# A change to a kernel

A Trainium2 kernel in raw Bass. Each change is traced through the code before it is run; then its result is given, and at the end why.

## The inputs

From the reference program:

~~~python
kernel_name = 'mk_xattn_seq_d2_seqx_r4_7c990b'
~~~

The reference program's inputs, by name, type and shape:

~~~text
x: float32 [8, 256, 512]
ctx_2048: float32 [8, 256, 512]
L0_xattn_theta_w: float32 [128, 256]
L0_xattn_theta_b: float32 [128]
L0_xattn_phi_w: float32 [128, 256]
L0_xattn_phi_b: float32 [128]
L0_xattn_g_w: float32 [128, 256]
L0_xattn_g_b: float32 [128]
L0_xattn_w_w: float32 [256, 128]
L0_xattn_w_b: float32 [256]
L0_xattn_bn_gamma: float32 [256]
L0_xattn_bn_beta: float32 [256]
L0_xattn_bn_mean: float32 [256]
L0_xattn_bn_var: float32 [256]
L1_xattn_ln1_scale: float32 [512]
L1_xattn_ln1_offset: float32 [512]
L1_xattn_wq1: float32 [512, 2048]
L1_xattn_bq1: float32 [2048]
L1_xattn_wk1: float32 [512, 2048]
L1_xattn_bk1: float32 [2048]
L1_xattn_wv1: float32 [512, 2048]
L1_xattn_bv1: float32 [2048]
L1_xattn_wo1: float32 [2048, 512]
L1_xattn_bo1: float32 [512]
L1_xattn_bias_k1: float32 [1, 1, 16, 128]
L1_xattn_bias_v1: float32 [1, 1, 16, 128]
L1_xattn_ln2_scale: float32 [512]
L1_xattn_ln2_offset: float32 [512]
L1_xattn_wq2: float32 [512, 2048]
L1_xattn_bq2: float32 [2048]
L1_xattn_wk2: float32 [512, 2048]
L1_xattn_bk2: float32 [2048]
L1_xattn_wv2: float32 [512, 2048]
L1_xattn_bv2: float32 [2048]
L1_xattn_wo2: float32 [2048, 512]
L1_xattn_bo2: float32 [512]
L1_xattn_bias_k2: float32 [1, 1, 16, 128]
L1_xattn_bias_v2: float32 [1, 1, 16, 128]
L1_xattn_ln_mlp_scale: float32 [512]
L1_xattn_ln_mlp_offset: float32 [512]
L1_xattn_w_fc1: float32 [512, 2048]
L1_xattn_b_fc1: float32 [2048]
L1_xattn_w_fc2: float32 [2048, 512]
L1_xattn_b_fc2: float32 [512]
~~~

## The kernel

This version passes the check below. Parts that the changes do not touch are left out, as marked.

~~~python
from contextlib import ExitStack
import numpy as np
import concourse.bass as bass
from concourse import mybir
F32 = mybir.dt.float32
F32R = mybir.dt.float32r
ALU = mybir.AluOpType
ACT = mybir.ActivationFunctionType
AX = mybir.AxisListType
B, TOK, D = 8, 256, 512
CI = 128
H, K, F = 16, 128, 2048
P = 128
EPS = 1e-5
HALVES = 2
HB = B // HALVES
TILES = HB * TOK // P
CH = D // P
LAYERS = 2
BODIES = H // 2
MBODIES = F // 256
HBODIES = LAYERS * BODIES
STREAM = HBODIES + MBODIES
SCALE = float(1.0 / np.sqrt(np.float32(K)))
# ... lines 25 to 66 stand in the diff
TO_V, TO_A = ("cT", "pg"), ("th", "M", "y", "wy")
def l0_units():
    units = [("pg", 0, 0), ("pg", 0, 1), ("th", 0, 0)]
    turns = [("cT", p, c) for p in range(2) for c in range(CH)]
    for b in range(HB):
        nxt = b + 1 < HB
        units += [("M", b, 0), turns.pop(0)]
        units += [("pg", b + 1, 0), ("pg", b + 1, 1)] if nxt else []
        units += [("y", b, 0), turns.pop(0)]
        units += [("th", b + 1, 0)] if nxt else []
        units += [("wy", b, 0), ("wy", b, 1)]
    return units
L0 = l0_units()
assert len(L0) == ZUNITS and ZUNITS % RING == 0
def l0_taken(c, by):
    return sum(u[0] in by for u in L0[:c + 1])
def bass_xattn(nc, x_in, ctx_in, thw, thb, pgw, pgb, www, bncol, wa, wk, wv, wb, hcol, vrow,
               lncol, f1col, orow, out):
    ctx = ExitStack()
    with ctx:
        def sb(name, shape, dt=F32):
            return ctx.enter_context(nc.sbuf_tensor(name, [P, *shape], dt))
        def pair(name, shape):
            return sb(name + "_hi", shape, F32R), sb(name + "_lo", shape, F32R)
        def sem(name):
            return ctx.enter_context(nc.semaphore(name))
# ... lines 93 to 113 left out
        aff = sb("aff", [2, 512])
# ... lines 115 to 119 left out
        ident = sb("ident", [P])
        hc = sb("hc", [4, 34])
        bkx = pair("bkx", [34])
        lnc = sb("lnc", [2, 3 * CH])
# ... lines 124 to 149 left out
        U = ctx.enter_context(nc.psum_tensor("U", [P, RING, 512], F32))
        S = ctx.enter_context(nc.psum_tensor("S", [P, 2, 512], F32))
        T = ctx.enter_context(nc.psum_tensor("T", [P, 2, 256], F32))
# ... lines 153 to 162 left out
        z_unit, z_free_v, z_free_a, z_hi, z_x = (sem("z_" + s) for s in ("unit", "free_v", "free_a", "hi", "x"))
        pro_unit, pro_hi, pro_v32, pro_free = (sem("pro_" + s) for s in ("unit", "hi", "v32", "free"))
        ln_stats, ln_mv, ln_eps, ln_rstd, ln_z = (sem("ln_" + s) for s in ("stats", "mv", "eps", "rstd", "z"))
        ln_T, ln_affine, ln_hi, ln_h, ln_bias = (sem("ln_" + s) for s in ("T", "affine", "hi", "h", "bias"))
        brow_in, apart = sem("brow_in"), sem("apart")
        a_unit, a_free, a_hi, a_v32 = (sem("a_" + s) for s in ("unit", "free", "hi", "v32"))
        a_logit, a_T, a_pv = (sem("a_" + s) for s in ("logit", "T", "pv"))
        a_rawmax, a_max, a_exp, a_rcp, a_prob = (sem("a_" + s) for s in ("rawmax", "max", "exp", "rcp", "prob"))
        a_pthi, a_pt, a_ohi, a_o = (sem("a_" + s) for s in ("pthi", "pt", "ohi", "o"))
        m_unit, m_gelu, m_hi, m_act, m_free = (sem("m_" + s) for s in ("unit", "gelu", "hi", "act", "free"))
        block = ctx.enter_context(nc.Block())
        def bank(c):
            return U[:, c % RING, :]
        def qslot(part, h):
            return qT[part][:, h, :]
        def kview(part, p, h):
            return kT[part][:, p, h, :, 0:256]
        def vview(part, p, pair_of):
# ... lines 181 to 186 stand in the diff
        @block.sync
        def _(sp):
            def group(w, e):
                return w[bass.ds(e, 1)].rearrange("a p c n -> (a p) c n")
            def l0_inputs(half):
                for src, dst in ((pgw, wpg), (thw, wth), (www, www_s)):
                    sp.dma_start(dst[:], src).then_inc(l0_w, 16)
                sp.dma_start(pgb_s[:], pgb.partition_broadcast(P)).then_inc(l0_w, 16)
                for b in range(HB):
                    for src, dst, s in ((ctx_in, c0, l0_c), (x_in, x0, l0_x)):
                        sp.dma_start(dst[:, 2 * b:2 * b + 2, :],
                                     src[half * 2 + b // 2, 2 * (b % 2):2 * (b % 2) + 2].rearrange("t p n -> p t n")).then_inc(s[b], 16)
                    if (half, b) == (0, 0):
                        for dst, src in ((thb_s, thb), (bnc, bncol), (hc, hcol), (lnc, lncol), (f1c, f1col)):
                            sp.dma_start(dst[:], src).then_inc(consts_in, 16)
            def bias_row(l, row):
                sp.wait_ge(ln_bias, l * TILES + CR1)
# ... lines 204 to 211 stand in the diff
                sp.wait_ge(split["q"], E + 1)
                sp.dma_start(raw_vq[:], group(wv, e + 1)).then_inc(raw_in["v"], 16)
                sp.dma_start(raw_vb[:], vrow[bass.ds(e + 1, 1)].rearrange("a b n -> (a b) n").partition_broadcast(P)).then_inc(raw_in["v"], 16)
                sp.wait_ge(split["o"], E + 1 + CR1)
                sp.dma_start(raw_ok[:], group(wk, e + 1)).then_inc(raw_in["k"], 16)
# ... lines 217 to 223 stand in the diff
                    sp.dma_start(raw_vq[:], wv[0]).then_inc(raw_in["v"], 16)
                    sp.dma_start(raw_vb[:], vrow[0].partition_broadcast(P)).then_inc(raw_in["v"], 16)
# ... lines 226 to 232 stand in the diff
                    weights(half, layer, BODIES - 1)
                sp.wait_ge(split["k"], half * HBODIES + HBODIES + 1)
                with sp.Fori(HBODIES, STREAM) as e:
                    sp.wait_ge(split["o"], half * STREAM + e + CR1)
                    sp.dma_start(raw_ok[:], group(wb, e).rearrange("p c (a n) -> p (c a) n", n=256)).then_inc(raw_in["o"], 16)
                    sp.wait_ge(split["q"], half * STREAM + e + 1)
                    sp.dma_start(raw_vq[:], group(wa, e + 1)).then_inc(raw_in["q"], 16)
        @block.gpsimd
        def _(pool):
            pool.sem_inc(split["o"], CR1)
            pool.sem_inc(ln_bias, CR1)
            pool.memset(ident[:], 0.0).then_inc(ident_zero, 1)
            pool.memset(minus_half[:], -0.5).then_inc(ident_zero, 1)
            pool.wait_ge(ident_zero, 2)
            pool.affine_select(out=ident[:], in_=ident[:], compare_op=ALU.not_equal, fill=1.0, base=0,
# ... lines 248 to 250 left out
            def halve(hi_lo, raw, m, count, hi_count):
                wait_apart(pool, raw_in[m], count)
                pool.tensor_copy(hi_lo[0][:], raw if isinstance(raw, bass.AP) else raw[:]).then_inc(hi_part, 1)
                pool.wait_ge(hi_part, hi_count)
                return pool.tensor_tensor(hi_lo[1][:], raw if isinstance(raw, bass.AP) else raw[:], f(hi_lo[0][:]), ALU.subtract)
            def halve_v(done, hi_count):
                halve(wvs, raw_vq, "v", done * 32, hi_count)
# ... lines 258 to 262 left out
            HI_HALF = 4 * HBODIES + 2 * MBODIES
# ... lines 264 to 270 left out
                    pool.tensor_tensor(x[:, t, :], x[:, t, :], brow[:], ALU.add).then_inc(ln_bias, 1)
            def attention(half, layer, g, kind):
                e = layer * BODIES + g
                n = pool.snap(half * HBODIES + e)
# ... lines 275 to 294 stand in the diff
                m = pool.snap(half * MBODIES + g)
                E = pool.snap(half * STREAM + g + HBODIES)
# ... lines 297 to 303 stand in the diff
                    add_bias(half * 3 + 2, 1)
                pool.wait_ge(m_unit, m * MUNITS + UNITS_M[first].index(("f", 1, 1)) + 1 + CR1)
                halve(wqs, raw_vq, "q", E * 16 + 32, hi0 + 2).then_inc(split["q"], 1)
# ... lines 307 to 317 stand in the diff
        @block.tensor
        def _(pe):
            pe.sem_inc(a_unit, CR1)
            pe.sem_inc(m_unit, CR1)
# ... lines 322 to 329 left out
            def proj_half(c, w, h, src, p, s):
                for ch in (2 * s, 2 * s + 1):
                    mm = product(bank(c), parts(w, ch, slice(h * P, h * P + P)),
                                 parts(src, ch, slice(p * 512, p * 512 + 512)), ch == 0, ch == CH - 1)
                return mm
            def v_half(c, p, pair_of, s):
                t = p * 512 + (2 * pair_of + s) * P
                for ch in range(CH):
                    mm = product(bank(c)[:, s * 256:s * 256 + 256], parts(cT, ch, slice(t, t + P)),
                                 parts(wvs, ch, slice(0, 256)), ch == 0, ch == CH - 1)
                return mm
            def out_tile(c, p, t):
                for h in range(2):
                    mm = product(bank(c), parts(oT, p, h, slice(t * P, t * P + P)),
                                 parts(wos, h, slice(0, D)), h == 0, h == 1)
                return mm
            def l0(half):
                pe.wait_ge(m_free, half * (8 * MBODIES) + CR4)
                pe.wait_ge(l0_w, half * 64 + 64)
                seen = set()
                for c, (kind, b, part) in enumerate(L0):
# ... lines 351 to 355 left out
                    if c >= RING:
                        by = TO_V if L0[c - RING][0] in TO_V else TO_A
                        free, per = (z_free_v, l0_taken(ZUNITS, TO_V)) if by is TO_V else (z_free_a, l0_taken(ZUNITS, TO_A))
                        pe.wait_ge(free, half * per + l0_taken(c - RING, by))
                    nv, na = l0_taken(ZUNITS, TO_V), l0_taken(ZUNITS, TO_A)
                    o = bank(c)
                    if kind == "cT":
                        for t in range(4):
                            mm = pe.transpose(o[:, t * P:t * P + P], c0[:, 4 * b + t, part * P:part * P + P], ident[:])
                    elif kind == "pg":
                        for i in range(2):
                            ch = 2 * part + i
                            for tt in range(2):
                                mm = pe.matmul(o[:, i * 256:i * 256 + 256], c0[:, 2 * b + tt, ch * P:ch * P + P],
                                               wpg[:, tt, :], start=tt == 0, stop=tt == 1)
                    elif kind == "th":
                        for tt in range(2):
                            mm = pe.matmul(o, wth[:, tt, :], x0[:, 2 * b + tt, :], start=tt == 0, stop=tt == 1)
                    elif kind == "M":
                        pe.wait_ge(z_free_v, half * nv + l0_taken(L0.index(("pg", b, 1)), TO_V))
                        for ch in range(CH):
                            mm = pe.matmul(o[:, 0:P], pg[:, ch, 0:P], pg[:, ch, P:2 * P], start=ch == 0, stop=ch == CH - 1)
                    elif kind == "y":
                        pe.wait_ge(z_free_a, half * na + l0_taken(L0.index(("M", b, 0)), TO_A))
                        mm = pe.matmul(o, msb[:], th[:], start=True, stop=True)
                    else:
                        if part == 0:
                            pe.wait_ge(z_free_a, half * na + l0_taken(L0.index(("y", b, 0)), TO_A))
                        mm = pe.matmul(o, www_s[:, part * P:part * P + P], y[:], start=True, stop=True)
                    mm.then_inc(z_unit, 1)
            def prologue(half):
                pe.wait_ge(split["k"], half * HBODIES + 1)
                pe.wait_ge(split["v"], half * HBODIES + 1)
                for c in range(4):
                    pe.wait_ge(ln_affine, half * 24 + c + 1)
                    for s in range(2):
                        mm = proj_half(c, wks, c, cT, 0, s) if c < 2 else v_half(c, 0, c - 2, s)
                    mm.then_inc(pro_unit, 1)
            def norm(l, p, c, free, count):
                pe.wait_ge(ln_z, l * TILES + 4 * p + 4)
                for ch in range(CH):
                    pe.wait_ge(free, count - 3 + ch)
                    for t in range(4):
                        mm = pe.transpose(bank(c + ch)[:, t * P:t * P + P], z[:, t, ch * P:ch * P + P], ident[:])
                    mm.then_inc(ln_T, 1)
# ... lines 401 to 414 stand in the diff
                            pe.wait_ge(ln_affine, turned)
                    if c == 0 and s == 0:
                        pe.wait_ge(split["q"], E + 1)
                        if kind == FIRST:
                            pe.wait_ge(ln_h, l * 8 + 4 + CR2)
                    if (what, p, i, s, kind) == ("q", 1, 0, 0, FIRST):
                        pe.wait_ge(ln_h, l * 8 + 8 + CR2)
                    if (what, i, s) == ("K", 0, 0):
                        pe.wait_ge(split["k"], n + 2)
                    if (what, i, s) == ("V", 0, 0):
                        pe.wait_ge(split["v"], n + 2)
                    if what == "q":
                        mm = proj_half(c, wqs, i, hT, p, s)
                    elif what in "kK":
                        mm = proj_half(c, wks, i, cT, p, s)
                    elif what in "vV":
                        mm = v_half(c, p, i, s)
                    else:
                        if (p, i) == (0, 0):
                            pe.wait_ge(split["o"], E + 1 + CR1)
                        if i in (0, 2):
                            pe.wait_ge(a_o, jb + 4 * p + (3 if i == 0 else 4) + CR1)
                        mm = out_tile(c, p, i)
                    if s == 1:
                        mm.then_inc(a_unit, 1)
# ... lines 440 to 446 stand in the diff
                        mm = product(S[:, qt, 0:258], parts(qT, h, slice(q0, q0 + P)), parts(kT, p, h, b), True, True)
                    mm.then_inc(a_logit, 1)
                def turn(j):
                    pe.wait_ge(a_prob, jb + j + 1)
                    pe.wait_ge(a_pt, jb + j + CR1)
                    for tt in range(2):
                        for qt in range(2):
                            mm = pe.transpose(T[:, tt, qt * P:qt * P + P],
                                              probs[:, j % 2, qt, tt * P:tt * P + P], ident[:])
                    mm.then_inc(a_T, 1)
                def values(j):
                    p, h, b = item(j)
                    pe.wait_ge(a_pt, jb + j + 1 + CR1)
                    pe.wait_ge(a_o, jb + j + CR1)
                    for tt in range(2):
                        mm = product(O[:, 0:256], parts(v, p, 2 * b + tt, slice(h * P, h * P + P)),
                                     parts(PT, tt), tt == 0, tt == 1)
                    mm.then_inc(a_pv, 1)
                c_next, turned = 0, {}
                for what, *a in steps(kind):
                    if what == "U":
                        unit(*a, turned.get(a[0]))
                        c_next = a[0] + 1
                    elif what == "L":
                        logits(*a)
                    elif what == "T":
                        turn(*a)
                    elif what == "P":
                        values(*a)
                    else:
                        p = a[0]
# ... lines 478 to 485 stand in the diff
                units = UNITS_M[first]
                l = half * 3 + 2
# ... lines 488 to 494 stand in the diff
                    if b_what == "w":
                        done = sum(u[0] == "w" for u in units[:c - RING + 1]) if c >= RING else c - 3
# ... lines 497 to 503 stand in the diff
                        if first:
                            pe.wait_ge(ln_h, l * 8 + 4 * p + 4 + CR2)
                        for s in range(2):
                            mm = proj_half(c, wqs, i, hT, p, s)
                        mm.then_inc(m_unit, 1)
                    else:
                        if (p, i) == (0, 0):
                            pe.wait_ge(split["o"], E + 1 + CR1)
# ... lines 512 to 522 stand in the diff
                        mm = pe.transpose(bank(2 + ch)[:, t * P:t * P + P], z[:, t, ch * P:ch * P + P], ident[:])
                    mm.then_inc(ln_T, 1)
            pe.wait_ge(ident_ready, 1)
            with pe.Fori(0, HALVES) as half:
                l0(half)
# ... lines 528 to 538 stand in the diff
        @block.scalar
        def _(act):
            act.sem_inc(a_exp, CR1)
            act.sem_inc(stored, CR1)
            act.wait_ge(consts_in, 16 * 5)
            act.activation(bkx[0][:], hc[:, 2, :], ACT.Copy).then_inc(bk_hi, 1)
            ZU_A, ZU_V = l0_taken(ZUNITS, TO_A), l0_taken(ZUNITS, TO_V)
            def l0(half):
                for c, (kind, b, part) in enumerate(L0):
                    o = bank(c)
                    if kind == "pg":
                        continue
                    act.wait_ge(z_unit, half * ZUNITS + c + 1)
                    if kind == "cT":
                        act.activation(cT[0][:, part, b * 512:b * 512 + 512], o, ACT.Copy).then_inc(z_hi, 1)
                    elif kind == "th":
                        act.activation(th[:], o, ACT.Identity, bias=thb_s[:, 0:1]).then_inc(z_free_a, 1)
                    elif kind == "M":
                        act.activation(msb[:], o[:, 0:P], ACT.Copy, scale=1.0 / D).then_inc(z_free_a, 1)
                    elif kind == "y":
                        act.activation(y[:], o, ACT.Copy).then_inc(z_free_a, 1)
                    else:
# ... lines 561 to 564 left out
                        act.activation(tmp[:, part, :], o, ACT.Identity, bias=bns[:, 1, part:part + 1],
                                       scale=bns[:, 0, part:part + 1]).then_inc(z_free_a, 1)
            def kv_hi(c, p, h, waits, b, count, hi, v32, col):
                if h < 2:
                    act.wait_ge(waits, count)
                    act.activation(kview(0, p, h), two(bank(c)), ACT.Identity, bias=col).then_inc(hi, 1)
                else:
                    act.wait_ge(v32, b)
                    act.activation(vview(0, p, h - 2), two(tmp[:, h - 2, :]), ACT.Copy).then_inc(hi, 1)
            def norm(l, li, p, c):
                for ch in range(CH):
                    k = 4 * p + ch
                    wait_apart(act, ln_T, l * 8 + k + 1)
                    wait_apart(act, ln_h, l * 8 + k - 1 + CR2)
                    act.activation(aff[:, k % 2, :], bank(c + ch), ACT.Identity, bias=lnc[:, 1, bass.ds(li * CH + ch, 1)],
                                   scale=lnc[:, 0, bass.ds(li * CH + ch, 1)]).then_inc(ln_affine, 1)
# ... lines 581 to 592 stand in the diff
                                       bias=hc[:, 0, bass.ds(head + i, 1)]).then_inc(a_hi, 1)
                    elif what in "kK":
                        wait_apart(act, a_unit, ub + c + 1 + CR1)
# ... lines 596 to 602 stand in the diff
                    act.wait_ge(a_T, jb + j - 1 + CR2)
                    for qt in range(2):
                        ins = act.activation(probs[:, j % 2, qt, 0:257], S[:, qt, 0:257], ACT.Exp,
                                             bias=nm[:, j % 2, qt:qt + 1], scale=SCALE,
                                             accum_out=sums[:, j % 2, qt:qt + 1])
                    ins.then_inc(a_exp, 1)
                def turned_hi(j):
                    act.wait_ge(a_T, jb + j + 1 + CR2)
                    act.wait_ge(a_pv, jb + j + CR1)
                    act.activation(PT[0][:], T[:], ACT.Copy).then_inc(a_pthi, 1)
                def o_hi(j):
                    p, h, b = item(j)
                    wait_apart(act, a_pv, jb + j + 1 + CR1)
                    act.activation(oT[0][:, p, h, b * 256:b * 256 + 256], O[:, 0:256], ACT.Identity,
                                   bias=hc[:, 3, bass.ds(head + h, 1)]).then_inc(a_ohi, 1)
                c_next = 0
                for what, *a in steps(kind):
                    if what == "U":
                        c_next = a[0] + 1
                        if a[1] == 1:
                            unit_hi(a[0])
                    elif what == "L":
                        if a[0] == 0:
                            softmax(0)
                    elif what == "T":
                        turned_hi(*a)
                        if a[0] + 1 < ITEMS:
                            softmax(a[0] + 1)
                    elif what == "P":
                        o_hi(*a)
                    elif kind == FIRST:
                        norm(half * 3 + layer, layer, a[0], c_next)
                    else:
                        norm(half * 3 + layer + 1, layer + 1, a[0], c_next)
            def mlp(half, g, first):
                m = half * MBODIES + g
                done = 0
                for c, (what, p, i) in enumerate(UNITS_M[first]):
                    if first and c == 2:
                        norm(half * 3 + 2, 2, 1, 2)
                    if what == "f":
                        wait_apart(act, m_unit, m * MUNITS + c + 1 + CR1)
                        wait_apart(act, m_act, m * 4 + done - 1 + CR2)
                        act.activation(tmp[:, i, :], bank(c), ACT.Gelu,
                                       bias=f1c[:, bass.ds(g * 2 + i, 1)]).then_inc(m_gelu, 1)
                        done += 1
            with act.Fori(0, HALVES) as half:
                l0(half)
                norm(half * 3, 0, 0, 0)
# ... lines 652 to 662 stand in the diff
                act.wait_ge(m_free, half * (8 * MBODIES) + 8 * MBODIES + CR4)
                for p in range(2):
                    act.dma_start(out[bass.ds(half * 2 + p, 1)].rearrange("a t p n -> p (a t) n"),
                                  x[:, 4 * p:4 * p + 4, :]).then_inc(stored, 16)
            act.wait_ge(stored, HALVES * 32 + CR1)
        @block.vector
        def _(dve):
            for s, k in ((m_free, CR4), (a_free, CR4), (z_x, CR2), (ln_h, CR2), (a_pt, CR1), (a_o, CR1), (m_act, CR2)):
# ... lines 671 to 683 left out
            def tile_stats(t):
                dve.bn_stats(stats[:, t % 4, :], x[:, t, :]).then_inc(ln_stats, 1)
# ... lines 686 to 691 left out
            def normalise(l, p):
                dve.wait_ge(ln_rstd, l * 2 + p + 1)
                for t in range(4):
                    dve.tensor_scalar(z[:, t, :], x[:, 4 * p + t, :], mv[:, t, 0:1], rstd[:, t:t + 1],
                                      ALU.subtract, ALU.mult).then_inc(ln_z, 1)
# ... lines 697 to 721 left out
            def k_lo(c, p, h, hi, hi_count, col, bk_col):
# ... lines 723 to 725 left out
                dve.wait_ge(hi, hi_count)
                return dve.scalar_tensor_tensor(out=kview(1, p, h), in0=two(bank(c)), scalar=col,
                                                in1=f(kview(0, p, h)), op0=ALU.add, op1=ALU.subtract)
            def v_lo(c, p, i, v32, v_count, hi, hi_count):
                dve.tensor_tensor(two(tmp[:, i, :]), two(bank(c)), vb[:].unsqueeze(1).to_broadcast([P, 2, 256]),
                                  ALU.add).then_inc(v32, 1)
                dve.wait_ge(v32, v_count)
                dve.wait_ge(hi, hi_count)
                return dve.tensor_tensor(vview(1, p, i), two(tmp[:, i, :]), f(vview(0, p, i)), ALU.subtract)
            def prologue(half):
                dve.wait_ge(z_x, half * TILES + TILES + CR2)
                for c in range(4):
                    dve.wait_ge(pro_unit, half * 4 + c + 1)
                    if c < 2:
                        ins = k_lo(c, 0, c, pro_hi, half * 4 + c + 1, hc[:, 1, c:c + 1], lambda t, c=c: t[:, c:c + 1])
                    else:
                        ins = v_lo(c, 0, c - 2, pro_v32, half * 2 + c - 1, pro_hi, half * 4 + c + 1)
                    ins.then_inc(pro_free, 1)
            def spread(l, p):
                for ch in range(CH):
                    k = p * CH + ch
                    to = slice(p * 512, p * 512 + 512)
                    dve.wait_ge(ln_affine, l * 8 + k + 1)
                    dve.tensor_copy(hT[0][:, ch, to], aff[:, k % 2, :]).then_inc(ln_hi, 1)
                    dve.wait_ge(ln_hi, l * 8 + k + 1)
                    dve.tensor_tensor(hT[1][:, ch, to], aff[:, k % 2, :], f(hT[0][:, ch, to]), ALU.subtract).then_inc(ln_h, 1)
# ... lines 752 to 766 stand in the diff
                                                       in1=f(qslot(0, i)), op0=ALU.add, op1=ALU.subtract)
                    elif what in "kK":
                        at = head + i + 2 * (what == "K")
                        dve.wait_ge(a_unit, ub + c + 1 + CR1)
                        ins = k_lo(c, p, i, a_hi, hi_count, hc[:, 1, bass.ds(at, 1)], lambda t: t[:, bass.ds(at, 1)])
                    elif what in "vV":
# ... lines 773 to 779 stand in the diff
                        t = 4 * p + i
                        dve.wait_ge(a_unit, ub + c + 1 + CR1)
                        ins = dve.tensor_tensor(x[:, t, :], x[:, t, :], bank(c), ALU.add)
                    ins.then_inc(a_free, 1)
# ... lines 784 to 788 left out
                def divide(j):
# ... lines 790 to 793 left out
                    for qt in range(2):
                        ins = dve.tensor_scalar(probs[:, r, qt, 0:256], probs[:, r, qt, 0:256], rs[:, r, qt:qt + 1], None, ALU.mult)
                    ins.then_inc(a_prob, 1)
                def turned_lo(j):
                    dve.wait_ge(a_pthi, jb + j + 1)
                    dve.tensor_tensor(PT[1][:], T[:], f(PT[0][:]), ALU.subtract).then_inc(a_pt, 1)
                def o_lo(j):
# ... lines 801 to 803 left out
                    dve.scalar_tensor_tensor(out=oT[1][:, p, h, to], in0=O[:, 0:256], scalar=hc[:, 3, bass.ds(head + h, 1)],
                                             in1=f(oT[0][:, p, h, to]), op0=ALU.add, op1=ALU.subtract).then_inc(a_o, 1)
                if kind == FIRST:
                    dve.wait_ge(z_x, half * TILES + TILES + CR2)
                    dve.wait_ge(a_free, ub + CR4)
                    moments(l, 1)
                for what, *a in steps(kind):
                    if what == "U":
# ... lines 812 to 828 stand in the diff
                        turned_lo(*a)
                        if a[0] + 1 < ITEMS:
                            divide(a[0] + 1)
                    elif what == "P":
                        o_lo(*a)
                    else:
                        spread(l if kind == FIRST else l + 1, a[0])
            def mlp(half, g, first):
                m = half * MBODIES + g
# ... lines 838 to 844 stand in the diff
                    if first and c == 2:
                        spread(l, 1)
                    if what == "f":
                        fs += 1
# ... lines 849 to 852 left out
                    else:
                        if first and i == 0:
                            dve.wait_ge(ln_bias, l * 8 + 4 * p + 4 + CR1)
                        t = 4 * p + i
                        dve.wait_ge(m_unit, m * MUNITS + c + 1 + CR1)
                        dve.tensor_tensor(x[:, t, :], x[:, t, :], bank(c), ALU.add).then_inc(m_free, 1)
            with dve.Fori(0, HALVES) as half:
# ... lines 860 to 870 stand in the diff
def _laid_out(i):
    a = {k.replace("L0_xattn_", "").replace("L1_xattn_", "L1"): np.ascontiguousarray(v) for k, v in i.items()}
    def col(vec):
        return vec.reshape(-1, P).T
# ... lines 875 to 877 left out
    def in_groups(w):
        return w.reshape(CH, P, -1, 256).transpose(2, 1, 0, 3)
# ... lines 880 to 885 left out
    vr = np.stack([np.concatenate([r.reshape(-1) for r in both(s)]).reshape(HBODIES, 256) for s in ("bv", "bias_v")], 1)
# ... lines 887 to 917 left out
~~~

## The check

Each version is built for the chip and then run in the instruction-level simulator with its race detector on. The run must end, and the outputs must be finite and agree with the reference within bounds. A version can fail by a data race, a semaphore race, a deadlock, NaN or inf, wrong values, a read of memory that it has not written, or a refusal by the build. The simulator fills memory that was never written with NaN and refuses most reads of bytes that still belong to an earlier tile. The race detector takes semaphore waits and drains, with what follows from them, as order. Queue order serves between TensorE's matmuls and transposes, except in the row-tile case below; on another engine it does not order a compute instruction's write after an earlier compute instruction's read, whatever the distance. It also counts as data races, when nothing orders them, two engines on one PSUM bank and 32-partition quadrant, reads included; two matmuls from different row tiles of one tiling mode into one bank and quadrant; and two Pool instructions in which different Q7 cores both read or both write the same 16 partitions, the cores being counted from each operand's start partition. A wait on an engine's compute instruction covers its earlier compute instructions. Most reads of SBUF or PSUM bytes last written under another tensor's name are refused, padding included.

## Change 1, to the kernel above

~~~diff
--- before.py
+++ after.py
@@ -25,42 +25,63 @@
 ITEMS = 8
 RING = 4
 CR4, CR2, CR1 = 4, 2, 1
+FIRST, MIDDLE, LAST, FINAL = range(4)
 UNITS_A = [("q", 0, 0), ("q", 0, 1), ("k", 1, 0), ("k", 1, 1), ("v", 1, 0), ("v", 1, 1), ("q", 1, 0), ("q", 1, 1),
            ("w", 0, 0), ("w", 0, 1), ("K", 0, 0), ("w", 0, 2), ("w", 0, 3), ("K", 0, 1), ("V", 0, 0), ("V", 0, 1),
            ("w", 1, 0), ("w", 1, 1), ("w", 1, 2), ("w", 1, 3)]
-UNITS = len(UNITS_A)
-UNIT = {u: c for c, u in enumerate(UNITS_A)}
-HI_UNITS = [c for c, u in enumerate(UNITS_A) if u[0] != "w"]
-V_UNITS = [c for c, u in enumerate(UNITS_A) if u[0] in "vV"]
+def units_of(kind):
+    return [u for u in UNITS_A if kind != FINAL or u[0] not in "KV"]
+def per_body(what, kind=MIDDLE):
+    return sum(u[0] in what for u in units_of(kind))
+def before(half, e, what):
+    return half * ((HBODIES - 1) * per_body(what) + per_body(what, FINAL)) + e * per_body(what)
+def nth(units, c, what):
+    return sum(u[0] in what for u in units[:c + 1])
+ALL, OPERANDS, VS = "qkvKVw", "qkvKV", "vV"
 UNITS_M = {first: [("f", 0, 0), ("f", 0, 1)] + rest for first, rest in (
     (True, [("w", 0, t) for t in range(4)] + [("f", 1, 0), ("f", 1, 1)] + [("w", 1, t) for t in range(4)]),
     (False, [("f", 1, 0), ("f", 1, 1)] + [("w", p, t) for p in range(2) for t in range(4)]))}
 MUNITS = 12
-FIRST, MIDDLE, LAST = range(3)
-W0_END = UNIT["w", 0, 3]
 def steps(kind):
-    halves = [(c, s) for c in range(2, 16) for s in ((1,) if UNITS_A[c][0] == "w" else (0, 1))]
+    units = units_of(kind)
+    halves = [(c, s) for c in range(2, len(units) - 4) for s in ((1,) if units[c][0] == "w" else (0, 1))]
     out = [("U", c, s) for c in (0, 1) for s in (0, 1)]
     def fill(n):
         for _ in range(n):
             out.append(("U", *halves.pop(0)))
-    for j in range(ITEMS):
+    def tail(t):
+        out.append(("U", units.index(("w", 1, t)), 1))
+    early, late = ((3, 2, 2, 3, 3, 3, 0), 0) if kind == FINAL else ((3, 3, 3, 3, 3, 3, 2), 2)
+    for j, n in enumerate(early):
         out.append(("L", j))
         if j == 0:
-            fill(3)
+            fill(n)
             continue
         out.append(("T", j - 1))
-        fill(1)
-        if (kind, j) in ((FIRST, 1), (LAST, ITEMS - 1)):
-            out.append(("Z", kind == FIRST))
-        fill(1)
+        fill(min(n, 1))
+        if (kind, j) == (FIRST, 1):
+            out.append(("Z", 1))
+        fill(min(n - 1, 1) if n else 0)
         out.append(("P", j - 1))
-        if j == ITEMS - 1:
-            out.append(("T", j))
-        fill(1)
+        fill(max(n - 2, 0))
+    j = ITEMS - 1
+    out += [("L", j), ("T", j - 1)]
+    fill(late)
+    if kind == FINAL:
+        out.append(("Z", 0))
+    out.append(("P", j - 1))
+    if kind == LAST:
+        out.append(("Z", 0))
+    fill(late // 2)
+    out.append(("T", j))
+    tail(0)
+    tail(1)
+    out.append(("P", j))
+    fill(late // 2)
+    tail(2)
+    tail(3)
     assert not halves
-    w = [("U", UNIT["w", 1, t], 1) for t in range(4)]
-    return out + [w[0], ("P", ITEMS - 1), *w[1:]]
+    return out
 def item(j):
     return j // 4, (j % 4) // 2, j % 2
 ZUNITS = 2 * CH + 7 * HB
@@ -181,6 +202,8 @@
             return v[part][:, p, 2 * pair_of:2 * pair_of + 2, :]
         def two(ap):
             return ap.rearrange("p (a n) -> p a n", a=2)
+        def kept(eng, value):
+            return value if isinstance(value, int) else eng.snap(value)
         def wait_apart(eng, sem, value):
             eng.wait_ge(sem, value)
             eng.sem_inc(apart, 1)
@@ -204,8 +227,8 @@
                 sp.dma_start(brow[:], orow[bass.ds(row, 1)].rearrange("a n -> (a n)").partition_broadcast(P)).then_inc(brow_in, 16)
             def weights(half, layer, g):
                 e = layer * BODIES + g
-                n = sp.snap(half * HBODIES + e)
-                E = sp.snap(half * STREAM + e)
+                n = kept(sp, half * HBODIES + e)
+                E = kept(sp, half * STREAM + e)
                 wait_apart(sp, split["k"], n + 1)
                 sp.wait_ge(split["o"], E + CR1)
                 sp.dma_start(raw_ok[:], group(wb, e).rearrange("p c (a n) -> p (c a) n", n=256)).then_inc(raw_in["o"], 16)
@@ -217,7 +240,7 @@
                 sp.wait_ge(split["v"], n + 2)
                 sp.dma_start(raw_vq[:], group(wa, e + 1)).then_inc(raw_in["q"], 16)
             for half in range(HALVES):
-                sp.wait_ge(a_unit, half * (UNITS * HBODIES) + CR1)
+                sp.wait_ge(a_unit, before(half, 0, ALL) + CR1)
                 l0_inputs(half)
                 if half == 0:
                     sp.dma_start(raw_ok[:], wk[0]).then_inc(raw_in["k"], 16)
@@ -226,7 +249,7 @@
                     sp.wait_ge(split["v"], 1)
                     sp.dma_start(raw_vq[:], wa[0]).then_inc(raw_in["q"], 16)
                 bias_row(half * 3, 0)
-                with sp.Fori(0, LAYERS) as layer:
+                for layer in range(LAYERS):
                     with sp.Fori(0, BODIES - 1) as g:
                         weights(half, layer, g)
                     bias_row(half * 3 + layer + 1, layer + 1)
@@ -275,20 +298,22 @@
                 E = pool.snap(half * STREAM + e)
                 hi0 = pool.snap(half * HI_HALF + e * 4 + HI0)
                 l = half * 3 + layer
+                units = units_of(kind)
                 if kind == FIRST:
                     rsqrt(l, 1)
-                pool.wait_ge(a_unit, n * UNITS + CR1)
+                ub = pool.snap(before(half, e, ALL))
+                pool.wait_ge(a_unit, ub + CR1)
                 pool.wait_ge(m_unit, half * (MUNITS * MBODIES) + CR1)
                 halve(wos, raw_ok[:].rearrange("p (c a) n -> p c (a n)", c=2), "o", E * 16 + 16, hi0 + 1).then_inc(split["o"], 1)
                 if kind == FIRST:
                     add_bias(l, 1)
-                pool.wait_ge(a_unit, n * UNITS + UNIT["k", 1, 1] + 1 + CR1)
+                pool.wait_ge(a_unit, ub + units.index(("k", 1, 1)) + 1 + CR1)
                 halve(wks, raw_ok, "k", n * 16 + 32, hi0 + 2).then_inc(split["k"], 1)
-                pool.wait_ge(a_free, n * UNITS + UNIT["v", 1, 1] + 1 + CR4)
+                pool.wait_ge(a_free, ub + units.index(("v", 1, 1)) + 1 + CR4)
                 halve_v(n + 2, hi0 + 3).then_inc(split["v"], 1)
-                pool.wait_ge(a_unit, n * UNITS + UNIT["q", 1, 1] + 1 + CR1)
+                pool.wait_ge(a_unit, ub + units.index(("q", 1, 1)) + 1 + CR1)
                 halve(wqs, raw_vq, "q", E * 16 + 32, hi0 + 4).then_inc(split["q"], 1)
-                if kind == LAST:
+                if kind >= LAST:
                     rsqrt(l + 1, 0)
                     add_bias(l + 1, 0)
             def mlp(half, g, first):
@@ -297,7 +322,7 @@
                 hi0 = pool.snap(half * HI_HALF + g * 2 + HI0 + 4 * HBODIES)
                 if first:
                     rsqrt(half * 3 + 2, 1)
-                pool.wait_ge(a_unit, half * (UNITS * HBODIES) + UNITS * HBODIES + CR1)
+                pool.wait_ge(a_unit, before(half + 1, 0, ALL) + CR1)
                 pool.wait_ge(m_unit, m * MUNITS + CR1)
                 halve(wos, raw_ok[:].rearrange("p (c a) n -> p c (a n)", c=2), "o", E * 16 + 16, hi0 + 1).then_inc(split["o"], 1)
                 if first:
@@ -307,11 +332,11 @@
             with pool.Fori(0, HALVES) as half:
                 rsqrt(half * 3, 0)
                 add_bias(half * 3, 0)
-                with pool.Fori(0, LAYERS) as layer:
+                for layer in range(LAYERS):
                     attention(half, layer, 0, FIRST)
                     with pool.Fori(1, BODIES - 1) as g:
                         attention(half, layer, g, MIDDLE)
-                    attention(half, layer, BODIES - 1, LAST)
+                    attention(half, layer, BODIES - 1, FINAL if layer == LAYERS - 1 else LAST)
                 mlp(half, 0, True)
                 with pool.Fori(1, MBODIES) as g:
                     mlp(half, g, False)
@@ -401,14 +426,15 @@
             def attention(half, layer, g, kind):
                 e = layer * BODIES + g
                 n = half * HBODIES + e
-                ub = pe.snap(n * UNITS)
+                units = units_of(kind)
+                ub = pe.snap(before(half, e, ALL))
                 jb = pe.snap(n * ITEMS)
                 E = pe.snap(half * STREAM + e)
                 l = half * 3 + layer
                 if kind == FIRST:
                     pe.wait_ge(pro_free, half * 4 + 4)
                 def unit(c, s, turned):
-                    what, p, i = UNITS_A[c]
+                    what, p, i = units[c]
                     if s == 0 or what == "w":
                         pe.wait_ge(a_free, ub + c - RING + 1 + CR4)
                         if turned is not None:
@@ -440,7 +466,7 @@
                 def logits(j):
                     p, h, b = item(j)
                     if b == 0:
-                        pe.wait_ge(a_free, ub + UNIT["q", p, h] + 1 + CR4)
+                        pe.wait_ge(a_free, ub + units.index(("q", p, h)) + 1 + CR4)
                     pe.wait_ge(a_exp, jb + j + CR1)
                     for qt in range(2):
                         q0 = b * 256 + qt * P
@@ -478,8 +504,6 @@
                         ln = l if kind == FIRST else l + 1
                         norm(ln, p, c_next, a_free, ub + c_next + CR4)
                         turned = {c_next + ch: ln * 8 + 4 * p + ch + 1 for ch in range(RING)}
-                        if c_next + RING > UNITS:
-                            raise ValueError("the norm's banks reach into the next body")
             def mlp(half, g, first):
                 m = half * MBODIES + g
                 E = pe.snap(half * STREAM + g + HBODIES)
@@ -488,7 +512,7 @@
                 pe.wait_ge(split["q"], E + 1)
                 for c, (what, p, i) in enumerate(units):
                     if first and (what, p, i) == ("w", 0, 0):
-                        norm_mlp(l, m)
+                        norm_mlp(half, l, m)
                     if first and c in range(2, 6):
                         pe.wait_ge(ln_affine, l * 8 + 4 + c - 2 + 1)
                     b_what = (units[c - RING] if c >= RING else ("w", 1, c))[0]
@@ -497,7 +521,7 @@
                         if not (first and c < 2):
                             pe.wait_ge(m_free, m * 8 + done + CR4)
                         else:
-                            pe.wait_ge(a_free, (half + 1) * (UNITS * HBODIES) - 3 + c + CR4)
+                            pe.wait_ge(a_free, before(half + 1, 0, ALL) - 3 + c + CR4)
                     else:
                         pe.wait_ge(m_gelu, m * 4 + sum(u[0] == "f" for u in units[:c - RING + 1]))
                     if what == "f":
@@ -512,11 +536,11 @@
                         if i == 0:
                             pe.wait_ge(m_act, m * 4 + 2 * p + 2 + CR2)
                         out_tile(c, p, i).then_inc(m_unit, 1)
-            def norm_mlp(l, m):
+            def norm_mlp(half, l, m):
                 pe.wait_ge(ln_z, l * TILES + 8)
                 for ch in range(CH):
                     if ch < 2:
-                        pe.wait_ge(a_free, (m + MBODIES) // MBODIES * (UNITS * HBODIES) - 1 + ch + CR4)
+                        pe.wait_ge(a_free, before(half + 1, 0, ALL) - 1 + ch + CR4)
                     else:
                         pe.wait_ge(m_gelu, m * 4 + ch - 1)
                     for t in range(4):
@@ -528,11 +552,11 @@
                 pe.wait_ge(z_free_v, (half + 1) * l0_taken(ZUNITS, TO_V))
                 norm(half * 3, 0, 0, z_free_a, (half + 1) * l0_taken(ZUNITS, TO_A))
                 prologue(half)
-                with pe.Fori(0, LAYERS) as layer:
+                for layer in range(LAYERS):
                     attention(half, layer, 0, FIRST)
                     with pe.Fori(1, BODIES - 1) as g:
                         attention(half, layer, g, MIDDLE)
-                    attention(half, layer, BODIES - 1, LAST)
+                    attention(half, layer, BODIES - 1, FINAL if layer == LAYERS - 1 else LAST)
                 mlp(half, 0, True)
                 with pe.Fori(1, MBODIES) as g:
                     mlp(half, g, False)
@@ -581,12 +605,13 @@
             def attention(half, layer, g, kind):
                 e = layer * BODIES + g
                 n = half * HBODIES + e
-                ub = act.snap(n * UNITS)
+                units = units_of(kind)
+                ub = act.snap(before(half, e, ALL))
                 jb = act.snap(n * ITEMS)
-                vb4 = act.snap(n * 4)
-                head = act.snap(e * 2)
+                vb4 = act.snap(before(half, e, VS))
+                head = kept(act, e * 2)
                 def unit_hi(c):
-                    what, p, i = UNITS_A[c]
+                    what, p, i = units[c]
                     if what == "q":
                         wait_apart(act, a_unit, ub + c + 1 + CR1)
                         act.activation(qslot(0, i), bank(c), ACT.Identity,
@@ -596,7 +621,7 @@
                         act.activation(kview(0, p, i), two(bank(c)), ACT.Identity,
                                        bias=hc[:, 1, bass.ds(head + i + 2 * (what == "K"), 1)]).then_inc(a_hi, 1)
                     elif what in "vV":
-                        act.wait_ge(a_v32, vb4 + V_UNITS.index(c) + 1)
+                        act.wait_ge(a_v32, vb4 + nth(units, c, VS))
                         act.activation(vview(0, p, i), two(tmp[:, i, :]), ACT.Copy).then_inc(a_hi, 1)
                 def softmax(j):
                     act.wait_ge(a_max, jb + j + 1)
@@ -652,11 +677,11 @@
                 act.wait_ge(z_x, half * TILES + TILES + CR2)
                 for c in range(4):
                     kv_hi(c, 0, c, pro_unit, half * 2 + c - 1, half * 4 + c + 1, pro_hi, pro_v32, hc[:, 1, c % 2:c % 2 + 1])
-                with act.Fori(0, LAYERS) as layer:
+                for layer in range(LAYERS):
                     attention(half, layer, 0, FIRST)
                     with act.Fori(1, BODIES - 1) as g:
                         attention(half, layer, g, MIDDLE)
-                    attention(half, layer, BODIES - 1, LAST)
+                    attention(half, layer, BODIES - 1, FINAL if layer == LAYERS - 1 else LAST)
                 mlp(half, 0, True)
                 with act.Fori(1, MBODIES) as g:
                     mlp(half, g, False)
@@ -752,15 +777,16 @@
             def attention(half, layer, g, kind):
                 e = layer * BODIES + g
                 n = half * HBODIES + e
-                ub = dve.snap(n * UNITS)
+                units = units_of(kind)
+                ub = dve.snap(before(half, e, ALL))
                 jb = dve.snap(n * ITEMS)
-                hb = dve.snap(n * len(HI_UNITS))
-                vb4 = dve.snap(n * 4)
-                head = dve.snap(e * 2)
+                hb = dve.snap(before(half, e, OPERANDS))
+                vb4 = dve.snap(before(half, e, VS))
+                head = kept(dve, e * 2)
                 l = half * 3 + layer
                 def unit_lo(c):
-                    what, p, i = UNITS_A[c]
-                    hi_count = hb + HI_UNITS.index(c) + 1 if c in HI_UNITS else None
+                    what, p, i = units[c]
+                    hi_count = hb + nth(units, c, OPERANDS)
                     if what == "q":
                         dve.wait_ge(a_hi, hi_count)
                         ins = dve.scalar_tensor_tensor(out=qslot(1, i), in0=bank(c), scalar=hc[:, 0, bass.ds(head + i, 1)],
@@ -773,7 +799,7 @@
                         if i == 0:
                             dve.wait_ge(split["v"], n + 1 + (what == "V"))
                         dve.wait_ge(a_unit, ub + c + 1 + CR1)
-                        ins = v_lo(c, p, i, a_v32, vb4 + V_UNITS.index(c) + 1, a_hi, hi_count)
+                        ins = v_lo(c, p, i, a_v32, vb4 + nth(units, c, VS), a_hi, hi_count)
                     else:
                         if kind == FIRST and i == 0:
                             dve.wait_ge(ln_bias, l * 8 + 4 * p + 4 + CR1)
@@ -812,17 +838,17 @@
                         c, s = a
                         if s == 1:
                             unit_lo(c)
-                        if kind == FIRST and a == [UNIT["q", 0, 1], 1]:
+                        if kind == FIRST and a == [1, 1]:
                             normalise(l, 1)
-                        if kind == LAST and UNITS_A[c][0] == "w":
+                        if kind >= LAST and units[c][0] == "w":
                             dve.wait_ge(a_free, ub + c + 1 + CR4)
-                            tile_stats(4 * UNITS_A[c][1] + UNITS_A[c][2])
-                        if kind == LAST and c == W0_END:
+                            tile_stats(4 * units[c][1] + units[c][2])
+                        if kind >= LAST and units[c] == ("w", 0, 3):
                             moments(l + 1, 0)
-                        if kind == LAST and a == [W0_END + 1, 0]:
-                            normalise(l + 1, 0)
                     elif what == "L":
                         max_of(*a)
+                        if kind >= LAST and a[0] == ITEMS - 2:
+                            normalise(l + 1, 0)
                         if a[0] == 0:
                             divide(0)
                     elif what == "T":
@@ -838,7 +864,7 @@
                 l = half * 3 + 2
                 fs = ws = 0
                 if first:
-                    dve.wait_ge(a_free, (half + 1) * (UNITS * HBODIES) + CR4)
+                    dve.wait_ge(a_free, before(half + 1, 0, ALL) + CR4)
                     moments(l, 1)
                     normalise(l, 1)
                 for c, (what, p, i) in enumerate(UNITS_M[first]):
@@ -860,11 +886,11 @@
                 l0(half)
                 spread(half * 3, 0)
                 prologue(half)
-                with dve.Fori(0, LAYERS) as layer:
+                for layer in range(LAYERS):
                     attention(half, layer, 0, FIRST)
                     with dve.Fori(1, BODIES - 1) as g:
                         attention(half, layer, g, MIDDLE)
-                    attention(half, layer, BODIES - 1, LAST)
+                    attention(half, layer, BODIES - 1, FINAL if layer == LAYERS - 1 else LAST)
                 mlp(half, 0, True)
                 with dve.Fori(1, MBODIES) as g:
                     mlp(half, g, False)
~~~

### Trace

1. The diff, hunk by hunk.
 - Constants: adds kind `FINAL` (no K or V units), the helpers `units_of`, `before` and `nth`, and a rewritten `steps`, which sets the issue order of units, items and norms for every kind.
 - `kept` passes Python ints through and snaps the rest.
 - SP: `weights` uses `kept`; the `a_unit` base becomes `before(half, 0, ALL)`; the layer loop is unrolled.
 - Pool: waits on `a_unit`/`a_free` are rebased; `kind >= LAST`.
 - PE: `units`, `ub` and the logits wait are rebased; the `ValueError` on norm banks is removed; the mlp and `norm_mlp` `a_free` counts are rebased.
 - ACT: `ub` and `vb4` are rebased; `head` uses `kept`.
 - DVE: `ub`, `hb` and `vb4` are rebased; `normalise(l + 1, 0)` moves to L6; the layer loop is unrolled.

2. Do the bases add up? A normal body has 20 units and FINAL has 16. One half is 15*20+16 = 316, and FINAL at e=15 starts at half*316+300. Operands are 12 per body and 8 in FINAL; V units are 4 and 2. Both 20 and 16 are multiples of RING=4, and each body starts on bank 0. The mlp wait `before(half + 1, 0, ALL) - 3 + c + CR4` at c=0 is 313 units, which is FINAL unit 12 on bank 0. `norm_mlp` at ch=0 needs 315, unit 14 on bank 2. The counts are right.

3. Does dropping K and V in FINAL leave a weight unsplit? Pool still runs `halve(wks, ...)` and `halve_v` there, so `split["k"]` reaches 17 after half 0, and `pe.wait_ge(split["k"], half * HBODIES + 1)` asks 17 in half 1. The hi_part base is therefore also unchanged. The padding of `wk`, `wv` and `vrow` to index 16 is in lines left out; the earlier code issued the same reads.

4. Are the ints legal? `kept` returns an int when layer and g are both Python ints. In SP half is a Python int too, and `bass.ds(e, 1)` gets either an int or an expression. On the other engines half is the loop value, so `snap` gets an expression; `head` is the value that can be an int and it goes through `kept`. Nothing here fails.

5. `steps(FINAL)`: halves are c=2..11: six two-part units and four w, 16 entries. early (3,2,2,3,3,3,0) sums to 16 and late is 0. By the end of j=3, units 2 to 6 are issued, so L4's wait for ("q",1,0), `ub + 7`, can be met. w00 comes in j=4 after P3; w02 and w03 in j=5. Z comes with c_next=12, on banks 0..3, last used by units 8..11; `count - 3 + ch` is ub+9+ch. Units 12..15 then wait on `turned`. FINAL closes.

6. `steps` for FIRST, MIDDLE and LAST: halves are c=2..15, ten two-part units and four w, 24 entries. early (3,3,3,3,3,3,2) takes 20: up to (13,1). Left are (14,0), (14,1), (15,0), (15,1). The tail of the code runs: `fill(late)` gives 14a and 14b; P6; `fill(late // 2)` gives 15a; T7; `tail(0)` is unit 16; `tail(1)` is unit 17; P7; the second `fill(late // 2)` gives 15b; `tail(2)` is 18; `tail(3)` is 19. The assert `not halves` holds.

7. Question: are the counts still right when unit 15 ends after 16 and 17? PE increments `a_unit` at s==1 only, so completions run 14, 16, 17, 15, 18, 19. DVE calls `unit_lo(c)` at s==1, so `a_free` rises in the same order, yet waits use the unit number c.

8. `a_unit` on DVE: unit 16 waits `ub + 17`, met when 17 is done (15+2). Unit 17 waits ub+18, met by 15b. PE reaches 15b after `values(7)`, which needs `a_pt` of item 7 (`turned_lo(7)` precedes unit 16 on DVE) and `a_o` of item 6. So body 0 keeps moving.

9. Bank 3 is used by units 15 and 19. Unit 19 on PE waits `a_free, ub + c - RING + 1 + CR4` = ub+16+CR4. DVE has reached ub+15 after unit 14 and ub+16 after unit 16, so the wait is met by unit 16, with unit 15 not yet evacuated. Does another wait close it? Unit 19 has i=3, so it has no `a_o` wait; unit 18 waits `a_o` jb+8+CR1, which is `o_lo(7)`. On DVE `o_lo(7)` stands before `unit_lo(15)`. PE's last word from DVE is thus earlier than the read `dve.tensor_tensor(two(tmp[:, i, :]), two(bank(c)), ...)` of bank 15%4=3. Unit 19's `out_tile` writes bank 3 with nothing ordering it after that read. The Trainium skill's PSUM page says the hardware does not arbitrate two engines on one bank and quadrant. This is a data race, present already in body 0 (FIRST), and again in each MIDDLE body.

10. LAST, at body 7: after unit 16 DVE runs `dve.wait_ge(a_free, ub + c + 1 + CR4)`, asking ub+17, while its own increments stand at ub+16. Units 17 and 15, which would raise it, follow on the same engine, and the printed increments of `a_free` are all DVE's. DVE stops for ever there. This is certain, but comes seven bodies after step 9.

11. Remaining places. In LAST, Z has c_next=15 on banks 3,0,1,2; the waits ub+12..ub+15 cover units 11..14, all done in order by then. `normalise` at L6 follows `moments` at unit 12 in j=5, and Pool's `rsqrt(l + 1, 0)` depends on nothing later than unit q11. The `tail(1)` unit uses columns of b=0, covered by `a_o` jb+7. No fault in these.

12. Two faults come from one cause: unit 15's second half issued behind units 16 and 17 while counts assume unit order. Body 0 of half 0 meets the unordered reuse of PSUM bank 3 by unit 19 against DVE's read of unit 15; body 7 would then hang on `a_free`. The race comes first in execution. Without the race the run would end in the deadlock instead. The forecast is a data race.

Verdict before the run: it fails with a data race (chance of passing: 3 in 100).

### Result

The version failed with a data race.

~~~text
PsumBankConflict: PSUM bank conflict (core 0): PE WRITE(U) and the earlier DVE READ(U) both use PSUM bank 3, partitions 0-31, and nothing orders them: the earlier instruction is DVE instruction #167 and engine PE is only synchronized with DVE instructions through #166.
Prior Instruction I-6964 : DVE TensorTensor wait:S[a_unit]>=R[DVE_tmp_6961] out=[dt.float32@tmp_set+512:[[1024, 128], [1, 512]]] in=[dt.float32@U_set+1536:[[2048, 128], [1, 512]], dt.float32@vb_set:[[256, 128], [0, 2], [1, 256]]] op=AluOpType.add  update:S[a_v32]++1
Current Instruction I-1938 :  PE Matmult wait:S[a_free]>=R[PE_tmp_1935] out=[dt.float32@U_set+1536:[[2048, 128], [1, 512]]] in=[dt.float32r@wos_hi_set:[[1024, 128], [1, 512]], dt.float32r@oT_hi_set+1408:[[2048, 128], [1, 128]]] start_tensor_calc=True stop_tensor_calc=False tile_size=(128, 128) tile_position=(0, 0) 
~~~

## Trying a fix

Step 9 found it: DVE #167, I-6964, is unit 15's read of bank 3 in `v_lo`; PE I-1938 is unit 19's `out_tile`, synchronized only through #166. Moving `fill(late // 2)` before `tail(0)` restores unit order, and removes step 10's wait too.

~~~diff
--- before.py
+++ after.py
@@ -75,8 +75,8 @@
     fill(late // 2)
     out.append(("T", j))
+    fill(late // 2)
     tail(0)
     tail(1)
     out.append(("P", j))
-    fill(late // 2)
     tail(2)
     tail(3)
~~~

All kinds now finish units in number order, so `ub + 16 + CR4` covers unit 15 before unit 19 writes, and LAST's `tile_stats` waits meet their own increments. `FINAL` has `late` 0 and keeps its order. PE, ACT and DVE all walk the same list, and 15b needs nothing from P7. The remaining risk is a fault hidden behind body 0, in the moved `normalise`, the `FINAL` norm or the half boundary, where some waits are in left-out lines. Chance of passing: 86 in 100.

The patched version passed the check.

The run confirms the cure in the simulator; the patched version was not run on a chip. 15b finishes before unit 16, so unit 19's count includes the bank's previous user. The wait of step 10 is not removed, as the try put it: it stays in the code and unit 16's own increment now meets it. No run shows that hang. What is given up: no half of unit 15 is left between P7 and `tail(2)`, so unit 18's wait for `o_lo(7)` has less PE work ahead of it.

## Why change 1 failed

Rule: two engines on one PSUM bank and quadrant must be ordered, as the PSUM page of the Trainium skill states. A semaphore count orders a reuse if it cannot be reached before the bank's previous user is done: it takes in that user's own increment, or one of a later compute instruction on the same engine. Otherwise another wait or an explicit drain has to give the order.

The kernel before the change issued every unit below 16 before the first `w[0]`, so a count of `a_free` meant a unit number. On a chip, overlap raises `PSUM_COLLISION`, and an early write spoils V data. Whether timing would hide it was not run.

The trace in hindsight. The forecast was right. Step 9 decided it, on the order found in steps 6 and 7.

Step 10's hang, not run, follows from the printed lines: in LAST unit 16 leaves `a_free` at ub+16+CR4 while DVE waits for ub+17+CR4. In the patched version unit 15 has already been counted, so unit 16's own increment meets that wait.

Step 3 leans on left-out padding and says so. Step 11's remark about `rsqrt` also rests on left-out lines, and it is false: `rstd` needs the statistics of w03, a later unit than q11, which DVE takes just before `moments`. No fault follows from that, since `normalise` at L6 comes after `moments`. The failing run settles the race only; it does not name the body.

To carry over. When a change reorders work whose semaphore waits use a unit's number as a count, list the completion order. For each reuse of a ring bank, check that the count cannot be reached before the bank's previous user is done, or that another wait orders the two.
